# Feed-forward block's self-attention pipeline: value matmuls moved one slot later and interleaved with the scores and transposes, with normalisation and output copies reordered across PE, DVE and ACT

A Trainium2 kernel in raw Bass, reviewed for correctness before it was run.

## The reference

~~~python
import numpy as np
import jax
import jax.numpy as jnp
def _softmax(x, axis=-1):
    return jax.nn.softmax(x, axis=axis)
def _gelu(x):
    return jax.nn.gelu(x, approximate=True)
def _silu(x):
    return jax.nn.silu(x)
def _sigmoid(x):
    return jax.nn.sigmoid(x)
def _layernorm(x, axis=-1, eps=1e-05):
    m = jnp.mean(x, axis=axis, keepdims=True)
    v = jnp.var(x, axis=axis, keepdims=True)
    return (x - m) / jnp.sqrt(v + eps)
def _scatter_add(tgt, idx, src, axis=0):
    return tgt.at[idx].add(src)
def _segment_sum(src, seg, n):
    return jax.ops.segment_sum(src, seg, n)
kernel_name = 'mk_xattn_ffn_d1_seqx_r8_f9d2fc'
def setup_inputs(seed: int=0):
    np.random.seed(seed)
    _w = jnp.asarray
    def _rec_inputs():
        import jax
        import jax.numpy as jnp
        _rk = jax.random.key(seed)
        x = 0.002226 + 0.9996 * jax.random.normal(jax.random.fold_in(_rk, 1), (64, 64, 128), jnp.float32)
        _lenS = 64 - jax.random.randint(jax.random.fold_in(_rk, 7), (64,), 0, max(1, 64 // 4) + 1, jnp.int32)
        _lenS2 = 64 - jax.random.randint(jax.random.fold_in(_rk, 8), (64,), 0, max(1, 64 // 4) + 1, jnp.int32)
        _ctx_1024P = jax.random.normal(jax.random.fold_in(_rk, 11), (64, 16, 128), jnp.float32)
        _ctx_1024c = jax.random.dirichlet(jax.random.fold_in(_rk, 511), 0.3 * jnp.ones((16,), jnp.float32), (64, 64))
        _ctx_1024t = jnp.einsum('bsk,bkd->bsd', _ctx_1024c, _ctx_1024P)
        _ctx_1024t = _ctx_1024t * jax.lax.rsqrt(jnp.mean(jnp.square(_ctx_1024t)) + 1e-12) * 0.953939
        ctx_1024 = -7.10856e-05 + 0.999911 * (_ctx_1024t + 0.3 * jax.random.normal(jax.random.fold_in(_rk, 611), (64, 64, 128), jnp.float32))
        return (x, ctx_1024)
    x, ctx_1024 = _rec_inputs()
    def _L0_xattn_setup():
        import jax, jax.numpy as jnp
        import numpy as np
        DIM = 128
        HEAD_DIM = 64
        NUM_HEADS = 8
        INNER = HEAD_DIM * NUM_HEADS
        ROT_DIM = HEAD_DIM
        ROPE_BASE = 10000.0
        EPS = 1e-05
        def layer_norm(x, g, b):
            mu = jnp.mean(x, axis=-1, keepdims=True)
            var = jnp.var(x, axis=-1, keepdims=True)
            return (x - mu) * jax.lax.rsqrt(var + EPS) * g + b
        def rope_rotate_k(k):
            n = k.shape[1]
            half = ROT_DIM // 2
            inv_freq = 1.0 / ROPE_BASE ** (jnp.arange(0, ROT_DIM, 2, dtype=jnp.float32) / ROT_DIM)
            theta = jnp.arange(n, dtype=jnp.float32)[:, None] * inv_freq[None, :]
            angles = jnp.concatenate([theta, theta], axis=-1)
            cos = jnp.cos(angles)[None, :, None, :].astype(k.dtype)
            sin = jnp.sin(angles)[None, :, None, :].astype(k.dtype)
            k_rope, k_pass = (k[..., :ROT_DIM], k[..., ROT_DIM:])
            neg_half = jnp.concatenate([-k_rope[..., half:], k_rope[..., :half]], axis=-1)
            k_rope = k_rope * cos + neg_half * sin
            return jnp.concatenate([k_rope, k_pass], axis=-1)
        key = jax.random.key(seed)
        ks = jax.random.split(key, 5)
        b, n, m = (8, 1024, 64)
        s = 1.0 / np.sqrt(DIM)
        return {'x': jax.random.normal(ks[0], (b, n, DIM), jnp.float32), 'latents': jax.random.normal(ks[1], (b, m, DIM), jnp.float32), 'gamma_x': jnp.ones((DIM,), jnp.float32), 'beta_x': jnp.zeros((DIM,), jnp.float32), 'gamma_l': jnp.ones((DIM,), jnp.float32), 'beta_l': jnp.zeros((DIM,), jnp.float32), 'Wq': jax.random.normal(ks[2], (DIM, INNER), jnp.float32) * s, 'Wkv': jax.random.normal(ks[3], (DIM, 2 * INNER), jnp.float32) * s, 'Wo': jax.random.normal(ks[4], (INNER, DIM), jnp.float32) * (1.0 / np.sqrt(INNER))}
    _L0_xattn_all = _L0_xattn_setup()
    _L0_xattn_in = {k: v for k, v in _L0_xattn_all.items() if k in ('gamma_x', 'beta_x', 'gamma_l', 'beta_l', 'Wq', 'Wkv', 'Wo')}
    del _L0_xattn_all
    def _L0_ffn_setup():
        import jax, jax.numpy as jnp
        import numpy as np
        B, S, H, NH, E, F = (4, 128, 128, 16, 8, 512)
        D = H // NH
        EPS = 1e-05
        def _layernorm(x, g, b):
            mu = jnp.mean(x, axis=-1, keepdims=True)
            var = jnp.var(x, axis=-1, keepdims=True)
            return (x - mu) * jax.lax.rsqrt(var + EPS) * g + b
        key = jax.random.key(seed)
        ks = jax.random.split(key, 16)
        s = 0.02
        return {'x': jax.random.normal(ks[0], (B, S, H), jnp.float32), 'ln1_g': jnp.ones((H,), jnp.float32), 'ln1_b': jnp.zeros((H,), jnp.float32), 'ln2_g': jnp.ones((H,), jnp.float32), 'ln2_b': jnp.zeros((H,), jnp.float32), 'wq': jax.random.normal(ks[1], (H, H), jnp.float32) * s, 'bq': jnp.zeros((H,), jnp.float32), 'wk': jax.random.normal(ks[2], (H, H), jnp.float32) * s, 'bk': jnp.zeros((H,), jnp.float32), 'wv': jax.random.normal(ks[3], (H, H), jnp.float32) * s, 'bv': jnp.zeros((H,), jnp.float32), 'wo': jax.random.normal(ks[4], (H, H), jnp.float32) * s, 'bo': jnp.zeros((H,), jnp.float32), 'gate_w': jax.random.normal(ks[5], (H, E), jnp.float32) * s, 'gate_b': jnp.zeros((E,), jnp.float32), 'w1': jax.random.normal(ks[6], (E, H, F), jnp.float32) * s, 'b1': jnp.zeros((E, F), jnp.float32), 'w2': jax.random.normal(ks[7], (E, F, H), jnp.float32) * s, 'b2': jnp.zeros((E, H), jnp.float32)}
    _L0_ffn_all = _L0_ffn_setup()
    _L0_ffn_in = {k: v for k, v in _L0_ffn_all.items() if k in ('ln1_g', 'ln1_b', 'ln2_g', 'ln2_b', 'wq', 'bq', 'wk', 'bk', 'wv', 'bv', 'wo', 'bo', 'gate_w', 'gate_b', 'w1', 'b1', 'w2', 'b2')}
    del _L0_ffn_all
    return {'x': x, 'ctx_1024': ctx_1024, 'L0_xattn_gamma_x': _L0_xattn_in['gamma_x'], 'L0_xattn_beta_x': _L0_xattn_in['beta_x'], 'L0_xattn_gamma_l': _L0_xattn_in['gamma_l'], 'L0_xattn_beta_l': _L0_xattn_in['beta_l'], 'L0_xattn_Wq': _L0_xattn_in['Wq'], 'L0_xattn_Wkv': _L0_xattn_in['Wkv'], 'L0_xattn_Wo': _L0_xattn_in['Wo'], 'L0_ffn_ln1_g': _L0_ffn_in['ln1_g'], 'L0_ffn_ln1_b': _L0_ffn_in['ln1_b'], 'L0_ffn_ln2_g': _L0_ffn_in['ln2_g'], 'L0_ffn_ln2_b': _L0_ffn_in['ln2_b'], 'L0_ffn_wq': _L0_ffn_in['wq'], 'L0_ffn_bq': _L0_ffn_in['bq'], 'L0_ffn_wk': _L0_ffn_in['wk'], 'L0_ffn_bk': _L0_ffn_in['bk'], 'L0_ffn_wv': _L0_ffn_in['wv'], 'L0_ffn_bv': _L0_ffn_in['bv'], 'L0_ffn_wo': _L0_ffn_in['wo'], 'L0_ffn_bo': _L0_ffn_in['bo'], 'L0_ffn_gate_w': _L0_ffn_in['gate_w'], 'L0_ffn_gate_b': _L0_ffn_in['gate_b'], 'L0_ffn_w1': _L0_ffn_in['w1'], 'L0_ffn_b1': _L0_ffn_in['b1'], 'L0_ffn_w2': _L0_ffn_in['w2'], 'L0_ffn_b2': _L0_ffn_in['b2']}
def reference(x, ctx_1024, L0_xattn_gamma_x, L0_xattn_beta_x, L0_xattn_gamma_l, L0_xattn_beta_l, L0_xattn_Wq, L0_xattn_Wkv, L0_xattn_Wo, L0_ffn_ln1_g, L0_ffn_ln1_b, L0_ffn_ln2_g, L0_ffn_ln2_b, L0_ffn_wq, L0_ffn_bq, L0_ffn_wk, L0_ffn_bk, L0_ffn_wv, L0_ffn_bv, L0_ffn_wo, L0_ffn_bo, L0_ffn_gate_w, L0_ffn_gate_b, L0_ffn_w1, L0_ffn_b1, L0_ffn_w2, L0_ffn_b2):
    import jax
    import jax.numpy as jnp
    def _L0_xattn_ref(x, latents, gamma_x, beta_x, gamma_l, beta_l, Wq, Wkv, Wo):
        import jax, jax.numpy as jnp
        import numpy as np
        DIM = 128
        HEAD_DIM = 64
        NUM_HEADS = 8
        INNER = HEAD_DIM * NUM_HEADS
        ROT_DIM = HEAD_DIM
        ROPE_BASE = 10000.0
        EPS = 1e-05
        def layer_norm(x, g, b):
            mu = jnp.mean(x, axis=-1, keepdims=True)
            var = jnp.var(x, axis=-1, keepdims=True)
            return (x - mu) * jax.lax.rsqrt(var + EPS) * g + b
        def rope_rotate_k(k):
            n = k.shape[1]
            half = ROT_DIM // 2
            inv_freq = 1.0 / ROPE_BASE ** (jnp.arange(0, ROT_DIM, 2, dtype=jnp.float32) / ROT_DIM)
            theta = jnp.arange(n, dtype=jnp.float32)[:, None] * inv_freq[None, :]
            angles = jnp.concatenate([theta, theta], axis=-1)
            cos = jnp.cos(angles)[None, :, None, :].astype(k.dtype)
            sin = jnp.sin(angles)[None, :, None, :].astype(k.dtype)
            k_rope, k_pass = (k[..., :ROT_DIM], k[..., ROT_DIM:])
            neg_half = jnp.concatenate([-k_rope[..., half:], k_rope[..., :half]], axis=-1)
            k_rope = k_rope * cos + neg_half * sin
            return jnp.concatenate([k_rope, k_pass], axis=-1)
        b, n, _ = x.shape
        m = latents.shape[1]
        h, d = (NUM_HEADS, HEAD_DIM)
        scale = d ** (-0.5)
        xn = layer_norm(x, gamma_x, beta_x)
        ln = layer_norm(latents, gamma_l, beta_l)
        q = (ln @ Wq).reshape(b, m, h, d)
        kv_x = xn @ Wkv
        k_x, v_x = (kv_x[..., :INNER], kv_x[..., INNER:])
        kv_l = ln @ Wkv
        k_l, v_l = (kv_l[..., :INNER], kv_l[..., INNER:])
        k_x = k_x.reshape(b, n, h, d)
        v_x = v_x.reshape(b, n, h, d)
        k_x = rope_rotate_k(k_x)
        q = jnp.transpose(q, (0, 2, 1, 3)) * scale
        k_x = jnp.transpose(k_x, (0, 2, 1, 3))
        v_x = jnp.transpose(v_x, (0, 2, 1, 3))
        k_l = jnp.transpose(k_l.reshape(b, m, h, d), (0, 2, 1, 3))
        v_l = jnp.transpose(v_l.reshape(b, m, h, d), (0, 2, 1, 3))
        k = jnp.concatenate([k_x, k_l], axis=2)
        v = jnp.concatenate([v_x, v_l], axis=2)
        sim = jnp.einsum('bhid,bhjd->bhij', q, k)
        attn = jax.nn.softmax(sim, axis=-1)
        out = jnp.einsum('bhij,bhjd->bhid', attn, v)
        out = jnp.transpose(out, (0, 2, 1, 3)).reshape(b, m, INNER)
        return out @ Wo
    def _L0_ffn_ref(x, ln1_g, ln1_b, ln2_g, ln2_b, wq, bq, wk, bk, wv, bv, wo, bo, gate_w, gate_b, w1, b1, w2, b2):
        import jax, jax.numpy as jnp
        import numpy as np
        B, S, H, NH, E, F = (4, 128, 128, 16, 8, 512)
        D = H // NH
        EPS = 1e-05
        def _layernorm(x, g, b):
            mu = jnp.mean(x, axis=-1, keepdims=True)
            var = jnp.var(x, axis=-1, keepdims=True)
            return (x - mu) * jax.lax.rsqrt(var + EPS) * g + b
        b, s, h = x.shape
        hn = _layernorm(x, ln1_g, ln1_b)
        q = (hn @ wq + bq).reshape(b, s, NH, D).transpose(0, 2, 1, 3)
        k = (hn @ wk + bk).reshape(b, s, NH, D).transpose(0, 2, 1, 3)
        v = (hn @ wv + bv).reshape(b, s, NH, D).transpose(0, 2, 1, 3)
        scores = jnp.einsum('bhqd,bhkd->bhqk', q, k) / jnp.sqrt(jnp.float32(D))
        attn = jax.nn.softmax(scores, axis=-1)
        o = jnp.einsum('bhqk,bhkd->bhqd', attn, v)
        o = o.transpose(0, 2, 1, 3).reshape(b, s, h)
        x = x + (o @ wo + bo)
        hn2 = _layernorm(x, ln2_g, ln2_b).reshape(-1, h)
        logits = hn2 @ gate_w + gate_b
        idx = jnp.argmax(logits, axis=-1)
        mid = jax.nn.relu(jnp.einsum('th,ehf->etf', hn2, w1) + b1[:, None, :])
        y = jnp.einsum('etf,efh->eth', mid, w2) + b2[:, None, :]
        moe = y[idx, jnp.arange(hn2.shape[0])]
        return x + moe.reshape(b, s, h)
    x = x + _L0_xattn_ref(ctx_1024, _layernorm(x, axis=-1), L0_xattn_gamma_x, L0_xattn_beta_x, L0_xattn_gamma_l, L0_xattn_beta_l, L0_xattn_Wq, L0_xattn_Wkv, L0_xattn_Wo)
    x = x + _L0_ffn_ref(_layernorm(x, axis=-1), L0_ffn_ln1_g, L0_ffn_ln1_b, L0_ffn_ln2_g, L0_ffn_ln2_b, L0_ffn_wq, L0_ffn_bq, L0_ffn_wk, L0_ffn_bk, L0_ffn_wv, L0_ffn_bv, L0_ffn_wo, L0_ffn_bo, L0_ffn_gate_w, L0_ffn_gate_b, L0_ffn_w1, L0_ffn_b1, L0_ffn_w2, L0_ffn_b2)
    return x
_drawn_inputs = setup_inputs
def setup_inputs(seed=0):
    import zlib
    import numpy as np
    out = dict(_drawn_inputs(seed))
    spreads = {'L0_xattn_gamma_x': (1.0, 0.2),
     'L0_xattn_beta_x': (0.0, 0.1),
     'L0_xattn_gamma_l': (1.0, 0.2),
     'L0_xattn_beta_l': (0.0, 0.1),
     'L0_ffn_ln1_g': (1.0, 0.6),
     'L0_ffn_ln1_b': (0.0, 0.8),
     'L0_ffn_ln2_g': (1.0, 0.2),
     'L0_ffn_ln2_b': (0.0, 0.406),
     'L0_ffn_bq': (0.0, 0.8),
     'L0_ffn_bk': (0.0, 0.8),
     'L0_ffn_bv': (0.0, 0.464),
     'L0_ffn_bo': (0.0, 0.1),
     'L0_ffn_gate_b': (0.0, 0.1),
     'L0_ffn_b1': (0.0, 0.542),
     'L0_ffn_b2': (0.0, 0.1)}
    factors = {'L0_ffn_wq': 8.0, 'L0_ffn_wk': 8.0, 'L0_ffn_wv': 4.866, 'L0_ffn_wo': 3.183}
    for name, (base, spread) in spreads.items():
        noise = np.random.default_rng([zlib.crc32(name.encode()), seed]).standard_normal(out[name].shape)
        drawn = base * np.exp(spread * noise) if base else spread * noise
        out[name] = jnp.asarray(drawn.astype(out[name].dtype))
    for name, factor in factors.items():
        out[name] = (out[name] * factor).astype(out[name].dtype)
    return out
~~~

## The kernel before

This version passed the check below.

Parts that the change does not touch are left out, as marked.

~~~python
from contextlib import ExitStack
import numpy as np
import concourse.bass as bass
from concourse import mybir
F32 = mybir.dt.float32
I32 = mybir.dt.int32
U32 = mybir.dt.uint32
ALU = mybir.AluOpType
ACT = mybir.ActivationFunctionType
AX = mybir.AxisListType
P = 128
B, S, D = 64, 64, 128
XH, XD = 8, 64
PAIRS = XH // 2
FH, FD = 16, 8
QUADS = 4
E, F = 8, 512
FC = F // P
EPS = 1e-5
TILES = B // 2
GB = 4
GROUPS = B // GB
UN = 8
ITER = B // UN
N = B * S
BLOCKS = N // P + E - 1
ROW = 2 * D + 1
NOWHERE = float(1 << 20)
VW = 34
C_ID, C_COS, C_SIN, C_TRI, C_HH = 0, 128, 192, 256, 384
C_E8, C_BLK, C_TOK, C_LNM, C_LNA = 388, 396, 396 + BLOCKS, 397 + BLOCKS, 398 + BLOCKS
C_W = 399 + BLOCKS
R_GX, R_BX, R_GL, R_BL, R_BO, R_G2, R_B2, R_GATE, R_MB2 = 0, 1, 2, 3, 4, 5, 6, 7, 8
R_N = 8 + E
K_G1, K_B1, K_BQ, K_BK, K_BV0, K_BV1, K_G2, K_B2, K_MB1 = range(9)
K_N = K_MB1 + E * FC
# ... lines 37 to 54 left out
def build(nc, kv_rows, x_tiles, consts, rows, cols, proj_w, xo_w, ffn_w, moe_w1, moe_w2, out):
    with ExitStack() as ctx:
        def sb(name, shape, dt=F32):
            return ctx.enter_context(nc.sbuf_tensor(name, shape, dt))
        def psum(name):
            return ctx.enter_context(nc.psum_tensor(name, [P, 512], F32))
        def sem(name):
            return ctx.enter_context(nc.semaphore(name))
# ... lines 63 to 93 left out
        pr = [sb(f"pr{i}", [P, 512]) for i in range(2)]
        prT = [sb(f"prT{i}", [P, 512]) for i in range(2)]
        nmax = [sb(f"nmax{i}", [P, 8]) for i in range(2)]
        esum = [sb(f"esum{i}", [P, 8]) for i in range(2)]
# ... lines 98 to 102 left out
        kT = [sb(f"kT{i}", [P, GB * S]) for i in range(2)]
        vb = [sb(f"vb{i}", [P, GB * QUADS * VW]) for i in range(2)]
        df = kvn
        on = [sb(f"on{i}", [P, S]) for i in range(2)]
# ... lines 107 to 131 left out
        NR = 6
# ... lines 133 to 139 left out
        sorted_rows = nc.dram_tensor("sorted_rows", [BLOCKS * P, ROW], F32).ap()
# ... lines 141 to 187 left out
        def apart(eng):
            eng.nop(nofuse=True)
        def pipeline(eng, slot, first=1):
            for i in range(-1, first):
# ... lines 192 to 221 left out
        f_pT_done = sem("f_pT_done")
        f_o_psum = sem("f_o_psum")
        f_rec = sem("f_rec")
        f_on = sem("f_on")
# ... lines 226 to 321 left out
        def _(pool):
            pool.memset(negh[:], -0.5).then_inc(ones_set, 1)
            pool.memset(ones128[:], 1.0).then_inc(ones128_set, 1)
            for i in range(2):
                for p in range(PAIRS):
                    pool.memset(qbd[i][p][:], 0.0)
                pool.memset(vb[i][:], 0.0).then_inc(zeros_set, 1)
            n_set = 2
            for i in range(2):
                v = vb[i].rearrange("p (n w) -> p n w", w=VW)
                for h in range(2):
                    pool.wait_ge(zeros_set, n_set)
# ... lines 334 to 433 left out
            pool.iota(tokf, pattern=[[P, TILES]], base=0, channel_multiplier=1,
                      allow_small_or_imprecise_dtypes=True).then_inc(tok_set, 1)
            pool.wait_ge(tok_set, 1)
            pool.wait_ge(filled, 16 * BLOCKS)
# ... lines 438 to 454 left out
        def _(act):
# ... lines 456 to 481 left out
            def u_copy(s, i, j):
                act.wait_ge(u_psum, s + 1)
                t = s // 2 if isinstance(s, int) else (UN // 2) * i + (j - 1) // 2
                if j % 2 == 1:
                    wait(act, o_psum, t - 1)
                q = ((j - 1) // 2) % 2
                dst = uT[q].rearrange("p (h b q) -> p h b q", h=XH, b=2)[:, :, (j - 1) % 2, :]
                act.activation(dst, bU[:].rearrange("p (h q) -> p h q", h=XH), ACT.Copy).then_inc(u_done, 1)
            def kvT_copy(g, par):
                act.wait_ge(kvT_psum, g + 1)
                wait(act, qkl_psum, GB * (g - 1))
                wait(act, kxr_psum, GB * (g - 1))
                act.activation(kvT[par][:], bX[:], ACT.Copy).then_inc(kvT_ready, 1)
            def slot(i, j):
                s, g, jj = UN * i + j, 2 * i + j // GB, j % GB
                if valid(s, B):
                    exps(s, j % 2)
                if valid(g + 1, GROUPS):
                    queries(GB * (g + 1) + jj, g + 1, (j // GB + 1) % 2, jj)
                if valid(s - 1, B):
                    u_copy(s - 1, i, j)
                if jj == 3 and valid(g + 2, GROUPS):
                    kvT_copy(g + 2, j // GB)
            pipeline(act, slot)
            act.wait_ge(ffn_in, 32)
            def hnT_copy(g, par):
                act.wait_ge(hT_psum, g + 1)
                wait(act, v_psum, g - 1)
                act.activation(hnT[par], bk[4][:, 0:2 * P], ACT.Identity, scale=colv[:, K_G1:K_G1 + 1],
                               bias=colv[:, K_B1:K_B1 + 1]).then_inc(hnT_ready, 1)
            def v_copy(g, par):
                act.wait_ge(v_psum, g + 1)
                wait(act, f_o_psum, GB * (g - 1))
                src = bk[6][:, 0:2 * P].rearrange("p (c a w) -> p c a w", c=2, w=32)
                dst = vb[par].rearrange("p (c b a w) -> p c b a w", c=2, b=2, w=VW)
                for b in range(2):
                    for h in range(2):
                        last = act.activation(dst[64 * h:64 * h + 64, :, b, :, 16 * h:16 * h + 16],
                                              src[64 * b:64 * b + 64, :, :, 16 * h:16 * h + 16], ACT.Copy)
                last.then_inc(v_done, 1)
            def f_exps(s, q):
                act.wait_ge(f_sub, s + 1)
                wait(act, f_pT_psum, s - 1)
                act.activation(pr[q][:], df[q][:], ACT.Exp, scale=float(FD) ** -0.5).then_inc(f_exp, 1)
            def f_pT(s, q):
                act.wait_ge(f_pT_psum, s + 1)
                wait(act, f_o_psum, s - 1)
                act.activation(prT[q][:], bk[2][:], ACT.Copy).then_inc(f_pT_done, 1)
            def oT_copy(s, i, j):
                act.wait_ge(f_onT_psum, s + 1)
                jb = (j - 3) % 4
                if jb % 2 == 0:
                    wait(act, f_wo_psum, t_of(i, j, 3) - 1)
                for h in range(2):
                    last = act.activation(oT[jb // 2][64 * h:64 * h + 64, S * (jb % 2):S * (jb % 2) + S],
                                          bk[3][0:64, 256 + 64 * h:256 + 64 * h + 64], ACT.Identity,
                                          bias=colv[0:64, K_BV0 + h:K_BV0 + h + 1])
                last.then_inc(f_oT_done, 1)
            def gT_copy(t, q):
                act.wait_ge(gT_psum, t + 1)
                wait(act, lg_psum, t - 1)
                act.activation(gT[q][:], bk[7][:, 256:384], ACT.Identity, scale=colv[:, K_G2:K_G2 + 1],
                               bias=colv[:, K_B2:K_B2 + 1]).then_inc(gT_done, 1)
            def slot2(i, j):
                s, g, jj, par = UN * i + j, 2 * i + j // GB, j % GB, j // GB
                if valid(s - 2, B):
                    f_pT(s - 2, j % 2)
                if valid(s - 3, B):
                    oT_copy(s - 3, i, j)
                if valid(s, B):
                    f_exps(s, j % 2)
                if jj == 1 and valid(g + 1, GROUPS):
                    v_copy(g + 1, (par + 1) % 2)
                if jj == 3 and valid(g + 2, GROUPS):
                    hnT_copy(g + 2, par)
                if j % 2 == 1 and valid(t_of(i, j, 7), TILES):
                    gT_copy(t_of(i, j, 7), ((j - 7) // 2) % 2)
            pipeline(act, slot2, first=2)
            act.wait_ge(eid_ready, 1)
            def mid_copy(n, q):
                act.wait_ge(m_1_psum, n + 1)
                wait(act, m_T_psum, n - 1)
                act.activation(mid[q][:], bk[1 + q][:], ACT.Copy).then_inc(m_mid, 1)
            def relu_half(n, q):
                e = expert(act, n)
                act.wait_ge(m_T_psum, n + 1)
                wait(act, m_2_psum, n - 1)
                for c in (0, 1):
                    last = act.activation(mT[q][:, c * P:(c + 1) * P], bk[3][:, c * P:(c + 1) * P], ACT.Relu,
                                          bias=colv[:, bass.ds(e * FC + (K_MB1 + c), 1)])
                last.then_inc(m_T_act, 1)
            def slot3(n, q):
                if valid(n - 1, BLOCKS):
                    relu_half(n - 1, 1 - q)
                if valid(n, BLOCKS):
                    mid_copy(n, q)
            blocks_pipeline(act, slot3)
        @block.vector
        def _(dve):
            dve.wait_ge(consts_in, 16)
            def ln_stats(g, par):
                dve.wait_ge(kv_in[par], 16 * (half_up(g) + 1))
                wait(dve, mv_ready, g)
                for b in range(GB):
                    last = dve.bn_stats(st6[:, 6 * b:6 * b + 6], group(kvraw[par], b))
                last.then_inc(stats_own, 1)
                dve.wait_ge(stats_own, g + 1)
                wait(dve, sc_ready, g - 1)
                apart(dve)
                for b in range(GB):
                    last = dve.bn_aggr(mv[par][:, 2 * b:2 * b + 2], st6[:, 6 * b:6 * b + 6])
                last.then_inc(mv_ready, 1)
            def half_up(g):
                return g // 2 if isinstance(g, int) else g_half[0]
            g_half = [None]
            def ln_apply(g, par):
                dve.wait_ge(sc_ready, g + 1)
                wait(dve, kvT_psum, g - 1)
                wait(dve, kvu_ready, g - 1)
                for b in range(GB):
                    last = dve.tensor_scalar(group(kvn[par], b), group(kvraw[par], b), mv[par][:, 2 * b:2 * b + 1],
                                             sc[par][:, b:b + 1], ALU.subtract, ALU.mult)
                last.then_inc(z_ready, 1)
            def kvu_copy(g, par):
                dve.wait_ge(kvn_ready, g + 1)
                wait(dve, u_psum, GB * (g - 1))
                dve.tensor_copy(kvu[par][:], kvn[par][:]).then_inc(kvu_ready, 1)
            def row_max(s, q):
                dve.wait_ge(s_psum, s + 1)
                wait(dve, exp_done, s - 1)
                dve.tensor_reduce(nmax[q][:, 0:PAIRS], bS[q][:].rearrange("p (a k) -> p a k", a=PAIRS), AX.X,
                                  ALU.max, negate=True).then_inc(max_done, 1)
            def pT_copy(s, q):
                dve.wait_ge(pT_psum, s + 1)
                wait(dve, u_psum, s - 1)
                dve.tensor_copy(prT[q][:], bPT[:]).then_inc(pT_done, 1)
            def rope(n, p):
                dve.wait_ge(kxr_psum, n + 1)
                wait(dve, rope_done, n - 1)
# ... lines 621 to 687 left out
                    dve.tensor_scalar(dst[:, :, h, :], src, colv[:, K_BQ:K_BQ + 1],
                                      cst[:, C_HH + h:C_HH + h + 1], ALU.add, ALU.mult)
                dve.tensor_scalar(kT[par][:], bk[5][:, GB * S:2 * GB * S], colv[:, K_BK:K_BK + 1], None,
                                  ALU.add).then_inc(qk_done, 1)
            def f_row_max(s, q):
                dve.wait_ge(f_s_psum, s + 1)
                sv = bS[q][:].rearrange("p (a k) -> p a k", a=8)
                wait(dve, f_sub, s - 1)
                dve.tensor_reduce(nmax[q][:], sv, AX.X, ALU.max, negate=True).then_inc(f_max, 1)
                dve.wait_ge(f_max, s + 1)
                wait(dve, f_exp, s - 1)
                dve.tensor_tensor(df[q].rearrange("p (a k) -> p a k", a=8), sv,
                                  nmax[q].rearrange("p (a k) -> p a k", k=1).to_broadcast([P, 8, S]),
                                  ALU.add).then_inc(f_sub, 1)
            def f_norm(s, q):
                dve.wait_ge(f_o_psum, s + 1)
                wait(dve, f_on, s - 1)
                ov = bk[3][:, 0:QUADS * VW].rearrange("p (a w) -> p a w", w=VW)
                rv = rsum[q].rearrange("p (a two) -> p a two", two=2)
                dve.reciprocal(rv, ov[:, :, 32:34]).then_inc(f_rec, 1)
                dve.wait_ge(f_rec, s + 1)
                wait(dve, f_onT_psum, s - 1)
                for h in range(2):
                    pp = slice(64 * h, 64 * h + 64)
                    last = dve.tensor_tensor(
                        on[q][pp, :].rearrange("p (a b d) -> p a b d", a=QUADS, b=2),
                        ov[pp, :, 0:32].rearrange("p a (b h d) -> p a b h d", b=2, h=2)[:, :, :, h, :],
                        rsum[q][pp, :].rearrange("p (a b d) -> p a b d", a=QUADS, d=1)
                        .to_broadcast([64, QUADS, 2, FD]), ALU.mult)
                last.then_inc(f_on, 1)
            def xf_add(t):
                dve.wait_ge(f_wo_psum, t + 1)
                if isinstance(t, int):
                    dve.wait_ge(a_res, t // 2 + 1)
                else:
                    dve.wait_ge(a_res, a_need[0])
                xv = payx(t, 1)[:, 0, :]
                dve.tensor_tensor(xv, bk[7][:, 0:D], xv, ALU.add).then_inc(xf_done, 1)
            a_need = [None]
            def b_stats(t, par):
                dve.wait_ge(xf_done, t + 1)
                wait(dve, b_mv, t)
                apart(dve)
                dve.bn_stats(st6t[:], payx(t, 1)[:, 0, :]).then_inc(b_own, 1)
                dve.wait_ge(b_own, t + 1)
                wait(dve, b_sc, t - 1)
                wait(dve, b_z, t - 1)
                apart(dve)
                dve.bn_aggr(mvt[par][:], st6t[:]).then_inc(b_mv, 1)
            def b_apply(t, par):
                dve.wait_ge(b_sc, t + 1)
                wait(dve, gT_psum, t - 1)
                wait(dve, b_g, t - 1)
                dve.tensor_scalar(hz[par][:], payx(t, 1)[:, 0, :], mvt[par][:, 0:1], sct[par][:, 0:1],
                                  ALU.subtract, ALU.mult).then_inc(b_z, 1)
            def lg_copy(t):
                dve.wait_ge(lg_psum, t + 1)
                dve.tensor_tensor(lg[:, bass.ts(t, E)], bk[7][:, 128:128 + E],
                                  rowb[:, R_GATE * D:R_GATE * D + E], ALU.add).then_inc(lg_done, 1)
            def slot2(i, j):
                s, g, jj, par = UN * i + j, 2 * i + j // GB, j % GB, j // GB
                if valid(s, B):
                    f_row_max(s, j % 2)
                if j % 2 == 0 and valid(t_of(i, j, 6), TILES):
                    b_apply(t_of(i, j, 6), ((j - 6) // 2) % 2)
                if j % 2 == 0 and valid(t_of(i, j, 8), TILES):
                    lg_copy(t_of(i, j, 8))
                if j % 2 == 1 and valid(t_of(i, j, 5), TILES):
                    t = t_of(i, j, 5)
                    a_need[0] = 2 * i + (j - 5) // 4 + 1
                    xf_add(t)
                if valid(s - 2, B):
                    f_norm(s - 2, j % 2)
                if jj == 0 and valid(g + 1, GROUPS):
                    qk_copy(g + 1, (par + 1) % 2)
                if j % 2 == 1 and valid(t_of(i, j, 5), TILES):
                    b_stats(t_of(i, j, 5), ((j - 5) // 2) % 2)
                if jj == 0 and valid(g + 2, GROUPS):
                    a_stats(g + 2, par)
                if jj == 2 and valid(g + 2, GROUPS):
                    a_apply(g + 2, par)
            pipeline(dve, slot2, first=2)
            steps = [0]
            def step(ins):
                steps[0] += 1
                ins.then_inc(route, 1)
                dve.wait_ge(route, steps[0])
            def te(t):
                return t.rearrange("p (t e) -> p t e", e=E)
            def over_e(t):
                return t.rearrange("p (t e) -> p t e", e=1).to_broadcast([P, TILES, E])
            def over_t(t):
                return t.rearrange("p (t e) -> p t e", t=1).to_broadcast([P, TILES, E])
            dve.wait_ge(lg_done, TILES)
            step(dve.tensor_reduce(rmx[:], te(lg[:]), AX.X, ALU.max))
            step(dve.tensor_tensor(te(ra), te(lg[:]), over_e(rmx[:]), ALU.is_ge))
            step(dve.tensor_tensor(te(rb), te(ra), over_t(cst[:, C_E8:C_E8 + E]), ALU.mult))
            step(dve.tensor_reduce(rmx[:], te(rb), AX.X, ALU.min))
            dve.tensor_tensor(te(oh[:]), over_t(cst[:, C_E8:C_E8 + E]), over_e(rmx[:]),
                              ALU.is_equal).then_inc(oh_ready, 1)
            dve.wait_ge(cnt_psum, 1)
            step(dve.tensor_copy(rcnt, bk[1][:, 0:TILES * E]))
            step(dve.tensor_copy(rpre, bk[0][:, 0:TILES * E]))
            src, dst, k = rcnt, ra, 1
            while k < TILES:
                dve.tensor_copy(dst[:, 0:k * E], src[:, 0:k * E])
                step(dve.tensor_tensor(dst[:, k * E:], src[:, k * E:], src[:, 0:(TILES - k) * E], ALU.add))
                src, dst, k = dst, (rb if dst is ra else ra), 2 * k
            total = src[:, (TILES - 1) * E:TILES * E]
            step(dve.tensor_scalar(sm8[0][:], total, float(P - 1), None, ALU.add))
            step(dve.tensor_copy(i8[0][:], sm8[0][:]))
            step(dve.tensor_scalar(i8[1][:], i8[0][:], 7, None, ALU.arith_shift_right))
            step(dve.tensor_copy(sm8[1][:], i8[1][:]))
            a, b, k = sm8[1], sm8[2], 1
            while k < E:
                dve.tensor_copy(b[:, 0:k], a[:, 0:k])
                step(dve.tensor_tensor(b[:, k:E], a[:, k:E], a[:, 0:E - k], ALU.add))
                a, b, k = b, (sm8[3] if b is sm8[2] else sm8[2]), 2 * k
            step(dve.tensor_tensor(sm8[4][:], a[:], sm8[1][:], ALU.subtract))
            step(dve.tensor_scalar(sm8[5][:], sm8[4][:], float(P), None, ALU.mult))
            step(dve.tensor_tensor(dst, src, rcnt, ALU.subtract))
            step(dve.tensor_tensor(rpre, rpre, dst, ALU.add))
            step(dve.tensor_tensor(te(rpre), te(rpre), over_t(sm8[5][:]), ALU.add))
            step(dve.tensor_tensor(rpre, rpre, oh[:], ALU.mult))
            step(dve.tensor_reduce(posf[:], te(rpre), AX.X, ALU.add))
            dve.tensor_copy(pos[:], posf[:]).then_inc(pos_ready, 1)
            step(dve.tensor_tensor(cmpb.rearrange("p (n e) -> p n e", e=E),
                                   sm8[4].rearrange("p (n e) -> p n e", n=1).to_broadcast([P, BLOCKS, E]),
                                   cst[:, C_BLK:C_BLK + BLOCKS].rearrange("p (n e) -> p n e", e=1)
                                   .to_broadcast([P, BLOCKS, E]), ALU.is_le))
            step(dve.tensor_reduce(eidf[:], cmpb.rearrange("p (n e) -> p n e", e=E), AX.X, ALU.add))
            step(dve.tensor_scalar(eidf[:], eidf[:], -1.0, None, ALU.add))
            dve.tensor_copy(eid[:], eidf[:]).then_inc(eid_ready, 1)
            dve.wait_ge(eid_ready, 1)
# ... lines 822 to 832 left out
            def result(n, q, r, e):
# ... lines 834 to 837 left out
                dve.wait_ge(m_yb, n + 1)
                sent = n // 2 if isinstance(n, int) else n_half[0]
                wait(dve, out_sent[q], 16 * sent)
                dve.tensor_copy(ids[q][:], hr[r][:, 2 * D:ROW]).then_inc(m_ids, 1)
                dve.tensor_tensor(ys[q], yb[q], hr[r][:, D:2 * D], ALU.add).then_inc(m_y, 1)
            n_half = [None]
            def slot3(n, k):
                e1 = expert(dve, n - 1) if valid(n - 1, BLOCKS) else None
                e2 = expert(dve, n - 2) if valid(n - 2, BLOCKS) else None
                if valid(n - 2, BLOCKS):
                    result(n - 2, k % 2, (k - 2) % NR, e2)
# ... lines 849 to 861 left out
        def _(pe):
# ... lines 863 to 868 left out
            for h in range(2):
                for p in range(PAIRS):
                    last = pe.matmul(bk[1 + h][:, p * D:(p + 1) * D], wvT[64 * h:64 * h + 64, p * P:(p + 1) * P],
                                     xo[64 * h:64 * h + 64, p * D:(p + 1) * D], start=True, stop=True)
                last.then_inc(wvo_ready, 1)
            pe.wait_ge(wvo_copied, 2)
# ... lines 875 to 880 left out
            def project(n, g, par, p):
# ... lines 882 to 886 left out
                w = slice(p * P, (p + 1) * P)
                pe.matmul(bQ[:, 0:half], wq[:, w], kv[:, :, S:2 * S], start=True, stop=True)
                pe.matmul(bQ[:, half:2 * half], wk[:, w], kv[:, :, S:2 * S], start=True, stop=True).then_inc(qkl_psum, 1)
                wait(pe, rope_mul, n)
                pe.matmul(bK[:, 0:half], wk[:, w], kv[:, :, 0:S], start=True, stop=True)
                pe.matmul(bK[:, half:2 * half], wks[:, w], kv[:, :, 0:S], start=True, stop=True).then_inc(kxr_psum, 1)
            def scores(s, g, par, b, q):
                if b == 0:
# ... lines 895 to 897 left out
                for p in range(PAIRS):
                    last = pe.matmul(bS[q][:, p * P:(p + 1) * P], qbd[par][p][:, b * P:(b + 1) * P],
                                     kk[par][p][:, b * P:(b + 1) * P], start=True, stop=True)
                last.then_inc(s_psum, 1)
            def p_transposes(s, q):
# ... lines 903 to 907 left out
            def values(s, g, par, b, q):
                pe.wait_ge(pT_done, s + 1)
                pe.wait_ge(kvu_ready, g + 1)
                wait(pe, u_done, s)
                pe.matmul(bU[:], group(kvu[par], b), prT[q][:], start=True, stop=True).then_inc(u_psum, 1)
            def outputs(t, q):
                pe.wait_ge(u_done, 2 * t + 2)
                wait(pe, x1_done, t)
                for h in range(XH):
                    col = ((h % 2) * PAIRS + h // 2) * D
                    last = pe.matmul(bO[:, 0:D], uT[q][:, h * P:(h + 1) * P], wvo[:, col:col + D],
                                     start=(h == 0), stop=(h == XH - 1))
                last.then_inc(o_psum, 1)
            def slot(i, j):
                s, g, jj, par = UN * i + j, 2 * i + j // GB, j % GB, j // GB
                if valid(s, B):
                    scores(s, g, par, jj, j % 2)
                if valid(s - 1, B):
                    p_transposes(s - 1, (j - 1) % 2)
                if valid(g + 1, GROUPS):
                    project(GB * (g + 1) + jj, g + 1, (par + 1) % 2, jj)
                if valid(s - 1, B):
                    gp = g if jj else g - 1
                    values(s - 1, gp, par if jj else (par + 1) % 2, (jj - 1) % GB, (j - 1) % 2)
                if j % 2 == 1 and valid(t_of(i, j, 3), TILES):
                    outputs(t_of(i, j, 3), ((j - 3) // 2) % 2)
                if jj == 3 and valid(g + 2, GROUPS):
                    kv_transposes(g + 2, par)
            pipeline(pe, slot)
            pe.wait_ge(ffn_in, 32)
            pe.wait_ge(x1_done, TILES)
            pe.wait_ge(u_done, B)
            pe.wait_ge(zeros_set, 6)
            def h_transposes(g, par):
                pe.wait_ge(a_z, 2 * g + 2)
                wait(pe, hnT_ready, g)
                for b in range(2):
                    last = pe.transpose(bk[4][:, b * P:(b + 1) * P], h2z[par][:, b * D:(b + 1) * D], ident)
                last.then_inc(hT_psum, 1)
            def qk(g, par):
                pe.wait_ge(hnT_ready, g + 1)
                wait(pe, qk_done, g)
                pe.matmul(bk[5][:, 0:GB * S], fwq, hnT[par], start=True, stop=True)
                pe.matmul(bk[5][:, GB * S:2 * GB * S], fwk, hnT[par], start=True, stop=True).then_inc(qk_psum, 1)
            def v(g, par):
                wait(pe, v_done, g)
                for b in range(2):
                    last = pe.matmul(bk[6][:, b * P:(b + 1) * P], hnT[par][:, b * P:(b + 1) * P], fwv,
                                     start=True, stop=True)
                last.then_inc(v_psum, 1)
            def f_scores_wait(s, g, b):
                if b == 0:
                    pe.wait_ge(qk_done, g + 1)
                wait(pe, f_sub, s - 1)
            def f_scores_quad(s, par, b, q, a):
                if a:
                    pe.wait_ge(f_quad, (QUADS - 1) * s + a)
                pp = slice(32 * a, 32 * a + 32)
                for k in range(2):
                    last = pe.matmul(bS[q][:, (2 * a + k) * S:(2 * a + k + 1) * S],
                                     qm[par][pp, (2 * b + k) * P:(2 * b + k + 1) * P],
                                     kT[par][pp, b * S:(b + 1) * S], start=True, stop=True)
                last.then_inc(f_quad if a < QUADS - 1 else f_s_psum, 1)
            def f_transposes_wait(s):
                pe.wait_ge(f_exp, s + 1)
                wait(pe, f_pT_done, s)
            def f_transpose(s, q, a):
                last = pe.transpose(bk[2][:, a * P:(a + 1) * P], pr[q][:, a * P:(a + 1) * P], ident)
                if a == QUADS - 1:
                    last.then_inc(f_pT_psum, 1)
            def f_values(s, g, par, b, q):
                pe.wait_ge(f_pT_done, s + 1)
                pe.wait_ge(v_done, g + 1)
                wait(pe, f_on, s)
                wait(pe, f_oT_done, s)
                for a in range(QUADS):
                    n = b * QUADS + a
                    last = pe.matmul(bk[3][:, a * VW:(a + 1) * VW], prT[q][:, a * P:(a + 1) * P],
                                     vb[par][:, n * VW:(n + 1) * VW], start=True, stop=True)
                last.then_inc(f_o_psum, 1)
            def on_transpose(s, q):
                pe.wait_ge(f_on, s + 1)
                wait(pe, f_oT_done, s)
                apart(pe)
                pe.transpose(bk[3][0:64, 256:384], on[q][:], ident).then_inc(f_onT_psum, 1)
            def wo(t, q):
                pe.wait_ge(f_oT_done, 2 * t + 2)
                wait(pe, xf_done, t)
                wait(pe, lg_done, t - 1)
                pe.matmul(bk[7][:, 0:D], oT[q][:], fwo, start=True, stop=True).then_inc(f_wo_psum, 1)
            def g_transpose(t, q):
                pe.wait_ge(b_z, t + 1)
                if valid(t + 1, TILES):
                    pe.wait_ge(xf_done, t + 2)
                else:
                    pe.wait_ge(lg_done, t)
                wait(pe, gT_done, t)
                pe.transpose(bk[7][:, 256:384], hz[q][:], ident).then_inc(gT_psum, 1)
            def gate(t, q):
                pe.wait_ge(gT_done, t + 1)
                wait(pe, lg_done, t)
                pe.matmul(bk[7][:, 128:128 + E], gT[q][:], gatew, start=True, stop=True).then_inc(lg_psum, 1)
            def slot2(i, j):
                s, g, jj, par = UN * i + j, 2 * i + j // GB, j % GB, j // GB
                if valid(s, B):
                    f_scores_wait(s, g, jj)
                for a in range(QUADS):
                    if valid(s, B):
                        f_scores_quad(s, par, jj, j % 2, a)
                    if a == 0 and valid(s - 2, B):
                        f_transposes_wait(s - 2)
                    if valid(s - 2, B):
                        f_transpose(s - 2, j % 2, a)
                if valid(s - 3, B):
                    on_transpose(s - 3, (j - 3) % 2)
                if jj == 0 and valid(g + 1, GROUPS):
                    qk(g + 1, (par + 1) % 2)
                if jj == 1 and valid(g + 1, GROUPS):
                    v(g + 1, (par + 1) % 2)
                if j % 2 == 1 and valid(t_of(i, j, 5), TILES):
                    wo(t_of(i, j, 5), ((j - 5) // 2) % 2)
                if jj == 3 and valid(g + 2, GROUPS):
                    h_transposes(g + 2, par)
                if j % 2 == 0 and valid(t_of(i, j, 8), TILES):
                    gate(t_of(i, j, 8), ((j - 8) // 2) % 2)
                if valid(s - 2, B):
                    old = jj < 2
                    f_values(s - 2, g - 1 if old else g, (par + old) % 2, (jj - 2) % GB, j % 2)
                if j % 2 == 1 and valid(t_of(i, j, 7), TILES):
                    g_transpose(t_of(i, j, 7), ((j - 7) // 2) % 2)
            pipeline(pe, slot2, first=2)
            pe.wait_ge(oh_ready, 1)
            pe.matmul(bk[0][:, 0:TILES * E], cst[:, C_TRI:C_TRI + P], oh[:], start=True, stop=True)
            pe.wait_ge(ones128_set, 1)
            pe.matmul(bk[1][:, 0:TILES * E], ones128[:], oh[:], start=True, stop=True).then_inc(cnt_psum, 1)
            pe.wait_ge(moe_in, 32)
            pe.wait_ge(eid_ready, 1)
            def rows_transpose(n, r):
                pe.wait_ge(hr_in[r], 16 * turn(n))
                wait(pe, m_hT, n)
                pe.transpose(bk[0][:, 0:P], hr[r][:, 0:D], ident).then_inc(m_hT_psum, 1)
            def turn(n):
                return n // NR + 1 if isinstance(n, int) else n_turn[0]
            n_turn = [None]
            def layer1(n, q, e):
                pe.wait_ge(m_hT, n + 1)
                wait(pe, m_mid, n - 1)
                pe.matmul(bk[1 + q][:], hT[q], w1s[:, bass.ds(e * F, F)], start=True, stop=True).then_inc(m_1_psum, 1)
            def mid_transposes(n, q):
                pe.wait_ge(m_mid, n + 1)
                wait(pe, m_T_act, n)
                wait(pe, m_T_dve, n)
                for c in range(FC):
                    last = pe.transpose(bk[3 + c // 2][:, (c % 2) * P:(c % 2 + 1) * P], mid[q][:, c * P:(c + 1) * P], ident)
                last.then_inc(m_T_psum, 1)
            def layer2(n, q, e):
                pe.wait_ge(m_T_act, n + 1)
                pe.wait_ge(m_T_dve, n + 1)
                wait(pe, m_yb, n - 1)
                for c in range(FC):
                    last = pe.matmul(bk[5 + q][:, 0:D], mT[q][:, c * P:(c + 1) * P],
                                     w2s[:, bass.ds(e * (FC * D) + c * D, D)], start=(c == 0), stop=(c == FC - 1))
                last.then_inc(m_2_psum, 1)
            def slot3(n, k):
                e0 = expert(pe, n) if valid(n, BLOCKS) else None
                e1 = expert(pe, n - 1) if valid(n - 1, BLOCKS) else None
                if valid(n + 1, BLOCKS):
                    rows_transpose(n + 1, (k + 1) % NR)
                if valid(n - 1, BLOCKS):
                    mid_transposes(n - 1, (k - 1) % 2)
                if valid(n, BLOCKS):
                    layer1(n, k % 2, e0)
                if valid(n - 1, BLOCKS):
                    layer2(n - 1, (k - 1) % 2, e1)
            for n in range(-2, NR):
                slot3(n, n % NR)
            with pe.Fori(1, (BLOCKS - 1) // NR) as i:
                for k in range(NR):
                    n_turn[0] = i + (k + 1) // NR + 1
                    slot3(NR * i + k, k)
            for n in range(NR * ((BLOCKS - 1) // NR), BLOCKS + 4):
                slot3(n, n % NR)
def kernel(x, ctx_1024, L0_xattn_gamma_x, L0_xattn_beta_x, L0_xattn_gamma_l, L0_xattn_beta_l, L0_xattn_Wq,
           L0_xattn_Wkv, L0_xattn_Wo, L0_ffn_ln1_g, L0_ffn_ln1_b, L0_ffn_ln2_g, L0_ffn_ln2_b, L0_ffn_wq, L0_ffn_bq,
           L0_ffn_wk, L0_ffn_bk, L0_ffn_wv, L0_ffn_bv, L0_ffn_wo, L0_ffn_bo, L0_ffn_gate_w, L0_ffn_gate_b,
           L0_ffn_w1, L0_ffn_b1, L0_ffn_w2, L0_ffn_b2):
    import concourse.bacc as bacc
    from concourse.bass_utils import run_bass_kernel_spmd
    a = np.asarray
    xs, cs = a(x), a(ctx_1024)
    kv_rows = np.concatenate([cs, xs], axis=1).transpose(1, 0, 2).reshape(P, B * D)
    x_tiles = xs.reshape(TILES, P, D).transpose(1, 0, 2).reshape(P, TILES * D)
# ... lines 1100 to 1120 left out
    args = {k: nc.dram_tensor(k, v.shape, F32, kind="ExternalInput").ap() for k, v in arrays.items()}
    out = nc.dram_tensor("out", [N, D], F32, kind="ExternalOutput").ap()
# ... lines 1123 to 1126 left out
~~~

## The change

The change keeps the tensor engine denser in the second pipeline by splitting the value matmuls into four quads. Each quad is issued beside a score quad and a probability transpose. The values therefore run three slots behind the scores instead of two, which gives `f_pT` a full slot to evacuate its bank. DVE normalises at the start of its slot, PE transposes the normalised output at the end of its slot, and ACT copies that transpose out last, so that no engine should wait on work issued just before.

~~~diff
--- before.py
+++ after.py
@@ -545,18 +545,18 @@
             def slot2(i, j):
                 s, g, jj, par = UN * i + j, 2 * i + j // GB, j % GB, j // GB
                 if valid(s - 2, B):
                     f_pT(s - 2, j % 2)
-                if valid(s - 3, B):
-                    oT_copy(s - 3, i, j)
                 if valid(s, B):
                     f_exps(s, j % 2)
                 if jj == 1 and valid(g + 1, GROUPS):
                     v_copy(g + 1, (par + 1) % 2)
                 if jj == 3 and valid(g + 2, GROUPS):
                     hnT_copy(g + 2, par)
                 if j % 2 == 1 and valid(t_of(i, j, 7), TILES):
                     gT_copy(t_of(i, j, 7), ((j - 7) // 2) % 2)
+                if valid(s - 3, B):
+                    oT_copy(s - 3, i, j)
             pipeline(act, slot2, first=2)
             act.wait_ge(eid_ready, 1)
             def mid_copy(n, q):
                 act.wait_ge(m_1_psum, n + 1)
@@ -745,8 +745,10 @@
                 dve.tensor_tensor(lg[:, bass.ts(t, E)], bk[7][:, 128:128 + E],
                                   rowb[:, R_GATE * D:R_GATE * D + E], ALU.add).then_inc(lg_done, 1)
             def slot2(i, j):
                 s, g, jj, par = UN * i + j, 2 * i + j // GB, j % GB, j // GB
+                if valid(s - 3, B):
+                    f_norm(s - 3, (j - 3) % 2)
                 if valid(s, B):
                     f_row_max(s, j % 2)
                 if j % 2 == 0 and valid(t_of(i, j, 6), TILES):
                     b_apply(t_of(i, j, 6), ((j - 6) // 2) % 2)
@@ -755,10 +757,8 @@
                 if j % 2 == 1 and valid(t_of(i, j, 5), TILES):
                     t = t_of(i, j, 5)
                     a_need[0] = 2 * i + (j - 5) // 4 + 1
                     xf_add(t)
-                if valid(s - 2, B):
-                    f_norm(s - 2, j % 2)
                 if jj == 0 and valid(g + 1, GROUPS):
                     qk_copy(g + 1, (par + 1) % 2)
                 if j % 2 == 1 and valid(t_of(i, j, 5), TILES):
                     b_stats(t_of(i, j, 5), ((j - 5) // 2) % 2)
@@ -974,18 +974,19 @@
             def f_transpose(s, q, a):
                 last = pe.transpose(bk[2][:, a * P:(a + 1) * P], pr[q][:, a * P:(a + 1) * P], ident)
                 if a == QUADS - 1:
                     last.then_inc(f_pT_psum, 1)
-            def f_values(s, g, par, b, q):
+            def f_values_wait(s, g):
                 pe.wait_ge(f_pT_done, s + 1)
                 pe.wait_ge(v_done, g + 1)
                 wait(pe, f_on, s)
                 wait(pe, f_oT_done, s)
-                for a in range(QUADS):
-                    n = b * QUADS + a
-                    last = pe.matmul(bk[3][:, a * VW:(a + 1) * VW], prT[q][:, a * P:(a + 1) * P],
-                                     vb[par][:, n * VW:(n + 1) * VW], start=True, stop=True)
-                last.then_inc(f_o_psum, 1)
+            def f_values(s, par, b, q, a):
+                n = b * QUADS + a
+                last = pe.matmul(bk[3][:, a * VW:(a + 1) * VW], prT[q][:, a * P:(a + 1) * P],
+                                 vb[par][:, n * VW:(n + 1) * VW], start=True, stop=True)
+                if a == QUADS - 1:
+                    last.then_inc(f_o_psum, 1)
             def on_transpose(s, q):
                 pe.wait_ge(f_on, s + 1)
                 wait(pe, f_oT_done, s)
                 apart(pe)
@@ -1010,17 +1011,20 @@
             def slot2(i, j):
                 s, g, jj, par = UN * i + j, 2 * i + j // GB, j % GB, j // GB
                 if valid(s, B):
                     f_scores_wait(s, g, jj)
+                old = jj < 3
                 for a in range(QUADS):
                     if valid(s, B):
                         f_scores_quad(s, par, jj, j % 2, a)
                     if a == 0 and valid(s - 2, B):
                         f_transposes_wait(s - 2)
                     if valid(s - 2, B):
                         f_transpose(s - 2, j % 2, a)
-                if valid(s - 3, B):
-                    on_transpose(s - 3, (j - 3) % 2)
+                    if a == 0 and valid(s - 3, B):
+                        f_values_wait(s - 3, g - 1 if old else g)
+                    if valid(s - 3, B):
+                        f_values(s - 3, (par + old) % 2, (jj - 3) % GB, (j - 3) % 2, a)
                 if jj == 0 and valid(g + 1, GROUPS):
                     qk(g + 1, (par + 1) % 2)
                 if jj == 1 and valid(g + 1, GROUPS):
                     v(g + 1, (par + 1) % 2)
@@ -1029,13 +1033,12 @@
                 if jj == 3 and valid(g + 2, GROUPS):
                     h_transposes(g + 2, par)
                 if j % 2 == 0 and valid(t_of(i, j, 8), TILES):
                     gate(t_of(i, j, 8), ((j - 8) // 2) % 2)
-                if valid(s - 2, B):
-                    old = jj < 2
-                    f_values(s - 2, g - 1 if old else g, (par + old) % 2, (jj - 2) % GB, j % 2)
                 if j % 2 == 1 and valid(t_of(i, j, 7), TILES):
                     g_transpose(t_of(i, j, 7), ((j - 7) // 2) % 2)
+                if valid(s - 3, B):
+                    on_transpose(s - 3, (j - 3) % 2)
             pipeline(pe, slot2, first=2)
             pe.wait_ge(oh_ready, 1)
             pe.matmul(bk[0][:, 0:TILES * E], cst[:, C_TRI:C_TRI + P], oh[:], start=True, stop=True)
             pe.wait_ge(ones128_set, 1)
~~~

## The check

The check is the build for the chip, then a run in the instruction-level simulator with its race detector on. The run must end, and the outputs must be finite and agree with the reference within bounds. The ways it can end:

A. it passes
B. a data race: two accesses to the same memory (SBUF, PSUM or DRAM) that nothing orders, a PSUM bank conflict among them
C. a semaphore race: a wait that different increments can meet, or an increment or clear that is not ordered with a wait and can change what the wait sees
D. deadlock or hang: instructions wait on each other for ever, whether the build finds the cycle, the simulator stops, or the run times out
E. NaN or inf turns up in an output or on the way
F. wrong values: finite, but they differ from the reference by more than the check allows
G. a read of memory that was never written or still holds another tile's data, or an access out of bounds
H. the build refuses the kernel: no space, an operand or instruction that the hardware rules do not allow, or a check of the builder such as low-precision accumulation
I. the chip stops the program with an error

## The review, before the run

The hidden helper `wait(eng, sem, n)` is taken as a `wait_ge` that is skipped for n ≤ 0. All its uses, such as `wait(pe, u_done, s)`, fit that reading. Let σ = UN*i + j be the slot number.

**Bank 3 (values, on-transpose).** PE writes columns 0:136 and 256:384. DVE reads the first range in `f_norm` and ACT reads the second in `oT_copy`. `f_values_wait` keeps `wait(pe, f_on, s)` and `wait(pe, f_oT_done, s)`, and `on_transpose` keeps `pe.wait_ge(f_on, s + 1)`. Only one engine is in the bank at a time. No race.

**prT, pr, bank 2.** `f_pT(s)` waits for `f_o_psum` ≥ s-1, so `f_values(s-2)` has finished with that half. `f_transposes_wait` still guards bank 2 through `f_pT_done`. Safe.

**on, rsum.** `f_norm(s-3)` and `on_transpose(s-3)` both use (j-3)%2. The waits on `f_on` and `f_onT_psum` cover reuse.

**Indices.** `old = jj < 3`, `(jj - 3) % GB` and `(par + old) % 2` select the right group, row and `vb` half for s-3. The single `f_o_psum` increment stays on quad 3, and PE matmuls complete in order. Counts match.

**Bank 7, oT.** `wo`, `gate` and `g_transpose` keep their order and waits. `wo` at slot σ needs `oT_copy(σ-4)`, which ACT issues in slot σ-1. Safe.

**vb and program order on ACT.** This place deserves the least trust. `v_copy(g)` refills a `vb` half after `wait(act, f_o_psum, GB * (g - 1))`. It is called as `v_copy(g + 1, ...)` at jj == 1, so at ACT slot 4g+1 it needs `f_o_psum` ≥ 4g. That requires `f_values(4g-1)`.

Before the change, PE ran `f_values(4g-1)` in slot 4g+1. It needed `f_oT_done` ≥ 4g-1, whose last increment is `oT_copy(4g-2)`. ACT issued that in the same slot 4g+1, ahead of `v_copy`, so the chain closed.

After the change, `f_values(4g-1)` is in PE slot 4g+2 and still needs `oT_copy(4g-2)`. ACT now issues `oT_copy(s - 3, i, j)` at the end of slot 4g+1, behind `v_copy`.

With g = 1 (i = 0, j = 5):
- ACT slot 5 runs `f_pT(3)` and `f_exps(5)`, then `v_copy(2)`. Its `v_psum` ≥ 3 is met by `v(2)` in PE slot 5. Its `f_o_psum` ≥ 4 is not met.
- PE slot 5 finishes `f_values(2)`, so `f_o_psum` = 3. It also finishes `wo(0)`, which needs `f_oT_done` ≥ 2, and `on_transpose(2)`.
- PE slot 6 reaches `f_values_wait(3, 0)`. `f_pT_done` ≥ 4, `v_done` ≥ 1 and `f_on` ≥ 3 hold. `f_oT_done` ≥ 3 does not, because only `oT_copy(0)` and `oT_copy(1)` have run.
- `oT_copy(2)` sits behind the blocked `v_copy(2)` in ACT's in-order stream.
- DVE slot 6 starts with `f_norm(3)`, which waits for `f_o_psum` ≥ 4 and cannot help.

ACT waits on `f_values(3)`, which waits on `oT_copy(2)`, which follows the waiting instruction on ACT. The cycle is independent of timing. Earlier groups escape it: `v_copy(0)` and `v_copy(1)` ask for counts of -4 and 0. No other increment of `f_o_psum` or `f_oT_done` appears in the code shown. Slots 0 to 5 otherwise complete, and no race or bad read precedes the stop.

**Other cross-engine loops.** PE σ needs `f_norm(σ-4)` from DVE σ-1, which needs `f_values(σ-4)` from PE σ-1. `h_transposes`, `qk` and `g_transpose` depend on earlier slots or on earlier work in the same slot. None of these closes a cycle.

**Numerics and build.** Operands, shapes and dtypes are those of the passing version.

Chances: A 2%, B 2%, C 1%, D 93%, E 0.5%, F 0.5%, G 0.5%, H 0.5%, I 0%.

Forecast: D

## The result

The version deadlocked.

~~~text
DeadlockException: Deadlock detected!
simulate(): machine quiescent with 47 timeline(s) still parked — deadlock:
  core 0 I-137: parked on SemWait { wait: SyncWait { sync_type: semaphore, id: 190, ant_name: Some("sorted_out"), wait_mode: sem_ge_imm, wait_value: Some(512), wait_reg: None }, receive_overhead_ns: 0 }
  core 0 I-1667: parked on SemWait { wait: SyncWait { sync_type: semaphore, id: 163, ant_name: Some("f_o_psum"), wait_mode: sem_ge_imm, wait_value: Some(4), wait_reg: None }, receive_overhead_ns: 8 }
  core 0 I-1668: parked on DeviceAcquire { device: Engine { engine: Activation, component: WAIT_STAGE }, role: OTHER, parts: DeviceParts { mask: 65535, mode: 0 } }
  core 0 I-1669: parked on DeviceAcquire { device: Engine { engine: Activation, component: WAIT_STAGE }, role: OTHER, parts: DeviceParts { mask: 65535, mode: 0 } }
  core 0 I-1670: parked on DeviceAcquire { device: Engine { engine: Activation, component: WAIT_STAGE }, role: OTHER, parts: DeviceParts { mask: 65535, mode: 0 } }
  core 0 I-1672: parked on DeviceAcquire { device: Engine { engine: Activation, component: WAIT_STAGE }, role: OTHER, parts: DeviceParts { mask: 65535, mode: 0 } }
  core 0 I-1673: parked on DeviceAcquire { device: Engine { engine: Activation, component: WAIT_STAGE }, role: OTHER, parts: DeviceParts { mask: 65535, mode: 0 } }
  core 0 I-1675: parked on DeviceAcquire { device: Engine { engine: Activation, component: WAIT_STAGE }, role: OTHER, parts: DeviceParts { mask: 65535, mode: 0 } }
  core 0 I-3015: parked on SemWait { wait: SyncWait { sync_type: semaphore, id: 163, ant_name: Some("f_o_psum"), wait_mode: sem_ge_imm, wait_value: Some(4), wait_reg: None }, receive_overhead_ns: 11 }
  core 0 I-528: parked on SemWait { wait: SyncWait { sync_type: semaphore, id: 148, ant_name: Some("a_h"), wait_mode: sem_ge_imm, wait_value: Some(8), wait_reg: None }, receive_overhead_ns: 35 }
  core 0 I-530: parked on DeviceAcquire { device: Engine { engine: Pool, component: WAIT_STAGE }, role: OTHER, parts: DeviceParts { mask: 65535, mode: 0 } }
  core 0 I-5799: parked on DeviceAcquire { device: Engine { engine: PE, component: WAIT_STAGE }, role: OTHER, parts: DeviceParts { mask: 65535, mode: 0 } }
  core 0 I-5799: parked on SemWait { wait: SyncWait { sync_type: semaphore, id: 167, ant_name: Some("f_oT_done"), wait_mode: sem_ge_imm, wait_value: Some(3), wait_reg: None }, receive_overhead_ns: 29 }
  core 0 I-5801: parked on DeviceAcquire { device: Engine { engine: PE, component: WAIT_STAGE }, role: OTHER, parts: DeviceParts { mask: 65535, mode: 0 } }
[cut]
~~~

## The repair

A later version passed the same check. Against the failing version:

~~~diff
--- before.py
+++ after.py
@@ -542,26 +542,26 @@
                 wait(act, lg_psum, t - 1)
                 act.activation(gT[q][:], bk[7][:, 256:384], ACT.Identity, scale=colv[:, K_G2:K_G2 + 1],
                                bias=colv[:, K_B2:K_B2 + 1]).then_inc(gT_done, 1)
             def slot2(i, j):
                 s, g, jj, par = UN * i + j, 2 * i + j // GB, j % GB, j // GB
                 if valid(s - 2, B):
                     f_pT(s - 2, j % 2)
                 if valid(s, B):
                     f_exps(s, j % 2)
-                if jj == 1 and valid(g + 1, GROUPS):
-                    v_copy(g + 1, (par + 1) % 2)
                 if jj == 3 and valid(g + 2, GROUPS):
                     hnT_copy(g + 2, par)
                 if j % 2 == 1 and valid(t_of(i, j, 7), TILES):
                     gT_copy(t_of(i, j, 7), ((j - 7) // 2) % 2)
                 if valid(s - 3, B):
                     oT_copy(s - 3, i, j)
+                if jj == 2 and valid(g + 1, GROUPS):
+                    v_copy(g + 1, (par + 1) % 2)
             pipeline(act, slot2, first=2)
             act.wait_ge(eid_ready, 1)
             def mid_copy(n, q):
                 act.wait_ge(m_1_psum, n + 1)
                 wait(act, m_T_psum, n - 1)
                 act.activation(mid[q][:], bk[1 + q][:], ACT.Copy).then_inc(m_mid, 1)
             def relu_half(n, q):
                 e = expert(act, n)
                 act.wait_ge(m_T_psum, n + 1)
@@ -1020,19 +1020,19 @@
                         f_transposes_wait(s - 2)
                     if valid(s - 2, B):
                         f_transpose(s - 2, j % 2, a)
                     if a == 0 and valid(s - 3, B):
                         f_values_wait(s - 3, g - 1 if old else g)
                     if valid(s - 3, B):
                         f_values(s - 3, (par + old) % 2, (jj - 3) % GB, (j - 3) % 2, a)
                 if jj == 0 and valid(g + 1, GROUPS):
                     qk(g + 1, (par + 1) % 2)
-                if jj == 1 and valid(g + 1, GROUPS):
+                if jj == 2 and valid(g + 1, GROUPS):
                     v(g + 1, (par + 1) % 2)
                 if j % 2 == 1 and valid(t_of(i, j, 5), TILES):
                     wo(t_of(i, j, 5), ((j - 5) // 2) % 2)
                 if jj == 3 and valid(g + 2, GROUPS):
                     h_transposes(g + 2, par)
                 if j % 2 == 0 and valid(t_of(i, j, 8), TILES):
                     gate(t_of(i, j, 8), ((j - 8) // 2) % 2)
                 if j % 2 == 1 and valid(t_of(i, j, 7), TILES):
                     g_transpose(t_of(i, j, 7), ((j - 7) // 2) % 2)
~~~

## Which parts matter

Each of these was run through the same check:

- only the part of the repair at lines 551 to 552 (from `if jj == 1 and valid(g + 1, GROUPS):`) of the failing version: deadlocked, as before
- only the part of the repair at lines 559 to 559 (from `pipeline(act, slot2, first=2)`) of the failing version: failed with a data race ("RaceCondition: Single-core race (core 0) / WRITE(vb0) without proper synchronization with prior op WRITE(vb0) which is Activation instruction #533, but this WRITE is only synchronized with Activation instructions through #532. / Prior Instruction I-1619 : ACT Activation wait:S[v_psum]>=1 out=[dt.float32@vb0_set:[[544, 64], [272, 2], [34, 4], [1, 16]]] in=[dt.float32@bank6_set:[[512, 64], [32, 8], [1, 16]], 0, 1, 0] func=ActivationFunctionType.Copy ")
- only the part of the repair at lines 1029 to 1029 (from `if jj == 1 and valid(g + 1, GROUPS):`) of the failing version: deadlocked, as before
- the repair without its part at lines 551 to 552 (from `if jj == 1 and valid(g + 1, GROUPS):`) of the failing version: failed with a data race ("RaceCondition: Single-core race (core 0) / WRITE(vb0) without proper synchronization with prior op WRITE(vb0) which is Activation instruction #533, but this WRITE is only synchronized with Activation instructions through #532. / Prior Instruction I-1619 : ACT Activation wait:S[v_psum]>=1 out=[dt.float32@vb0_set:[[544, 64], [272, 2], [34, 4], [1, 16]]] in=[dt.float32@bank6_set:[[512, 64], [32, 8], [1, 16]], 0, 1, 0] func=ActivationFunctionType.Copy ")
- the repair without its part at lines 559 to 559 (from `pipeline(act, slot2, first=2)`) of the failing version: deadlocked, as before
- the repair without its part at lines 1029 to 1029 (from `if jj == 1 and valid(g + 1, GROUPS):`) of the failing version: passed the check

## Why

The fault is a cycle between two in-order instruction streams, ACT and PE, in the `slot2` pipeline. By the code one edit is enough to make it: on ACT, `oT_copy(s - 3, i, j)` moved from before `v_copy(g + 1, (par + 1) % 2)` to the end of the slot. PE's value matmuls also moved from `s - 2` to `s - 3`, but `f_values(4g-1)` waits for `oT_copy(4g-2)` in either place, so the cycle does not need that move. No run separates the two edits.

**Counting the trip i = 0, j = 5 on ACT.** Here s = 5, g = 1 and jj = 1.
- In code order ACT issues `f_pT(3)`, `f_exps(5)`, `v_copy(2)` and, last, `oT_copy(2)`.
- `v_copy(2)` executes `wait(act, f_o_psum, GB * (g - 1))` with g = 2, which is `f_o_psum` ≥ 4.
- `f_o_psum` gains one per slot, on quad 3 of `f_values`, so the fourth increment belongs to s = 3.

**The trip i = 0, j = 6 on PE.** Here s - 3 = 3.
- `f_values_wait(3, 0)` precedes the four `f_values` quads in code order.
- It contains `wait(pe, f_oT_done, s)`, so `f_oT_done` ≥ 3.
- The third increment is the end of `oT_copy(2)`, which stands behind the blocked `v_copy(2)` on ACT.

ACT therefore waits for `f_values(3)`. PE stands in front of `f_values(3)` waiting for `oT_copy(2)`, and `oT_copy(2)` is behind ACT's wait.

**The message agrees.**
- I-1667 is parked on `f_o_psum` ≥ 4, with later instructions queued for Activation's WAIT_STAGE.
- I-5799 is parked on `f_oT_done` ≥ 3, with I-5801 queued for PE's.
- A second waiter on `f_o_psum` ≥ 4, I-3015, fits `f_norm(3)` on DVE, which needs 3 + 1. It is a victim of the cycle, not a member.
- The lines on `a_h` and `sorted_out` look like consequences, but the code that increments those two is left out.

Groups 0 and 1 ask for counts of -4 and 0, so the cycle first closes at group 2. In the old code `oT_copy(4g-2)` came before `v_copy(g+1)` in ACT slot 4g+1, and `f_values(4g-1)` ran in PE slot 4g+1. The wait could be met.

**The repair.** It moves `v_copy` behind `oT_copy` and one slot later, to `jj == 2`. In ACT slot 4g+2, `oT_copy(4g-2)` was already issued in slot 4g+1. `f_values(4g-1)` in PE slot 4g+2 can then run and supply the count. This cures the order itself: the wait in `v_copy` stays, and still protects the `vb` half from being overwritten early.

**The part runs.**
- The repair without line 1029, the move of `v` to `jj == 2` on PE, passed. Line 1029 alone deadlocked. It has no part in the cure.
- The deletion at 551–552 alone, or the repair without the insertion at 559, deadlocked. By the code no `v_copy` call is then left in `slot2`, so `v_done` is not raised there. Those messages are not printed.
- The insertion without the deletion raced. Two `v_copy` calls per group write the same `vb` half. Both such runs stopped on `vb0` with a prior write waiting on `v_psum` ≥ 1, so they say nothing about group 2.

Deletion and insertion are two halves of one move, and both are needed.

The runs do not separate the two effects of that move. By the code, `v_copy` kept at `jj == 1` but placed after `oT_copy` would also break this cycle, and so would `jj == 2` at the old place. Neither was run. The split into quads and the move of `f_norm` remain in the passing version, so they are not faults in themselves.

## On a chip

By the code, a chip would hang as well: the cycle rests on program order and semaphore counts, not on timing. The Trainium skill, "PSUM — Partial Sum Buffer", says ScalarE's queue is strict FIFO and that PE's matmuls start and complete in program order, so `oT_copy(2)` cannot overtake the blocked `v_copy(2)`. No chip run is shown.

## The review in hindsight

The review named the fault and the letter. The deciding step was to read the new position of `oT_copy` against the wait of `v_copy`, now ahead of it in ACT's stream, rather than only checking that each buffer still had its guards. It turned `GB * (g - 1)` into "needs `f_o_psum` ≥ 4g" and found that the supplier, `f_values(4g-1)`, had slipped to PE slot 4g+2 and still needs `oT_copy(4g-2)`; the second of these is what closes the cycle. It then put numbers to g = 1. Its predicted waits, `f_o_psum` ≥ 4 on ACT and `f_oT_done` ≥ 3 on PE, are the values in the message, and its remark that DVE's `f_norm(3)` waits for the same count fits I-3015.

It read the hidden `wait` helper as skipped for n ≤ 0. That was an assumption it stated, and the message agrees with the resulting counts.

## What to carry to other kernels

When a stage of a software pipeline moves by a slot, list every wait in other engines that counts its increments, including refills that run once per group, and recompute the slot in which each count is reached. When a call moves later inside one engine's slot, check each wait it now stands behind: if meeting that wait needs the moved call, the order is a cycle. Test the first trip at which the wait's count becomes positive, since here groups 0 and 1 passed and group 2 stopped.
